# A change to a kernel

A Trainium2 kernel in raw Bass. Each change is traced through the code before it is run; then its result is given, and at the end why.

## The inputs

From the reference program:

~~~python
kernel_name = 'mk_sandwich_d1_jaxref_r8_1c7572'
~~~

The reference program's inputs, by name, type and shape:

~~~text
L0_attn_hidden_states: float32 [2, 1024, 128]
L0_attn_W_basis: float32 [64, 128]
L0_attn_W_v: float32 [128, 128]
L0_attn_b_v: float32 [128]
L0_attn_W_o: float32 [128, 128]
L0_attn_b_o: float32 [128]
L0_ffn_gate_w: float32 [64, 128]
L0_ffn_gate_bias: float32 [64]
L0_ffn_Wg: float32 [64, 88, 128]
L0_ffn_Wu: float32 [64, 88, 128]
L0_ffn_Wd: float32 [64, 128, 88]
L0_ffn_Sg: float32 [176, 128]
L0_ffn_Su: float32 [176, 128]
L0_ffn_Sd: float32 [128, 176]
~~~

## The kernel

This version passes the check below. Parts that the changes do not touch are left out, as marked.

~~~python
from contextlib import ExitStack
import numpy as np
import concourse.bass as bass
from concourse import mybir
F32 = mybir.dt.float32
F32R = mybir.dt.float32r
BF16 = mybir.dt.bfloat16
I32 = mybir.dt.int32
U32 = mybir.dt.uint32
ACT = mybir.ActivationFunctionType
ALU = mybir.AluOpType
AX = mybir.AxisListType
P = 128
# ... lines 14 to 19 left out
TAKEN = -3e38
NO_SCORE = 3e38
PACK = 8
PER_CHUNK = P // PACK
def build(nc, x, w_basis_t, w_v, b_v, w_o_t, b_o, gate_w_t, gate_bias, w_experts, w_shared_up,
# ... lines 25 to 28 left out
    QUADS = TILES // 4
    QPB = seq // 512
    TPB = seq // P
    ROUNDS, SETS = w_experts.shape[0], w_experts.shape[1]
    SHARED, _, TWO_S = w_shared_up.shape
    SROWS = TWO_S // 2
# ... lines 35 to 38 left out
    E = EXPERTS
    GE = E // GROUPS
# ... lines 41 to 47 stand in the diff
    PAIR_TILES = (ST * P * CHOSEN + E * (P - 1)) // P
# ... lines 49 to 55 stand in the diff
    out_tiles = out.rearrange("b (t p) c -> p (b t) c", p=P)
    pair_x = nc.dram_tensor("pair_x", [PAIR_TILES * P, C], F32, kind="Internal").ap()
    pair_y = nc.dram_tensor("pair_y", [PAIR_TILES * P, C], F32, kind="Internal").ap()
    with ExitStack() as ctx:
        early = ExitStack()
        def sb_early(name, shape, dt=F32):
            return early.enter_context(nc.sbuf_tensor(name, shape, dt))
        def sb(name, shape, dt=F32):
            return ctx.enter_context(nc.sbuf_tensor(name, shape, dt))
        def sem(name):
            return ctx.enter_context(nc.semaphore(name))
        ps = ctx.enter_context(nc.psum_tensor("ps", [P, 8, 512], F32))
        ident = sb("ident", [P, P])
# ... lines 69 to 83 left out
        wc_mean = sb("wc_mean", [P, 2])
# ... lines 85 to 90 stand in the diff
        w_raw = sb("w_raw", [P, 2 * SETS, 3 * P])
        w_hi = sb("w_hi", [P, SETS, 2 * P], F32R)
        w_lo = sb("w_lo", [P, SETS, 2 * P], F32R)
        x2_rows = sb("x2_rows", [P, ST, C])
        weights = sb("weights", [P, ST, E])
        place = sb("place", [P, ST, E])
# ... lines 97 to 103 stand in the diff
        f_mv = sb("f_mv", [P, 2, 2])
# ... lines 105 to 132 left out
        xn2 = sb_early("xn2", [P, 4, C])
# ... lines 134 to 147 left out
        left = sb_early("left", [P, 4, E + 1])
# ... lines 149 to 153 left out
        winv = sb_early("winv", [P, 4])
# ... lines 155 to 158 left out
        marks = sb_early("marks", [P, ST, E], BF16)
        before = sb_early("before", [P, P], BF16)
        ones = sb_early("ones", [P, P], BF16)
# ... lines 162 to 172 stand in the diff
        during = ExitStack()
        def sb_during(name, shape):
            return during.enter_context(nc.sbuf_tensor(name, shape, F32))
        pair_in = sb_during("pair_in", [P, 4, 4, C])
        pair_xt = sb_during("pair_xt", [P, 2, 2 * P])
        pair_g = sb_during("pair_g", [P, 2, UNIT_TILES, HID])
# ... lines 179 to 184 stand in the diff
        s_x = [sem(f"x_loaded{q}") for q in range(QUADS)]
# ... lines 186 to 193 left out
        s_dve = sem("dve_step")
# ... lines 195 to 221 left out
        s_xn2 = sem("xn2_ready")
# ... lines 223 to 232 left out
        s_picked = sem("picked_scores_ready")
        s_winv = sem("weight_sum_inverted")
        s_route = sem("route_ready")
# ... lines 236 to 253 left out
        s_down = sem("down_done")
# ... lines 255 to 265 left out
        s_mark = sem("choices_marked")
        s_cnt = sem("counts_psum")
        s_tiles = sem("tiles_counted")
# ... lines 269 to 274 stand in the diff
        s_tab = sem("unit_table_ready")
        s_ysh = sem("shared_y_kept")
        s_yshp = sem("shared_y_turned_psum")
        s_ysht = sem("shared_y_turned")
        s_scat = [sem(f"pairs_scattered{k}") for k in range(CHOSEN)]
# ... lines 280 to 292 left out
        s_half = sem("pairs_halved")
# ... lines 294 to 299 stand in the diff
        def stage(name):
# ... lines 301 to 303 left out
        def stages(names):
            return [stage(name) for name in names.split()]
        PE_ORDER = stages(
# ... lines 307 to 340 stand in the diff
            return 2 + 2 * (r % 2)
        def rows_before(q, r):
            mine = rows_bank(q, r)
            own = range(mine, mine + 1 + q % QPB)
            found = [k for k, (p, n) in enumerate(ROWS[:4 * q + r])
# ... lines 346 to 363 left out
        FIRST = [(q, c, False) for q in range(QUADS) for c in range(SHARED)]
        FIRST += [(q, c, True) for q in DENSE for c in range(SETS)]
        FIRST_STEPS = len(FIRST)
        SHARED_STEPS = QUADS * SHARED
# ... lines 368 to 377 left out
        def is_routed(s):
            return s >= FIRST_STEPS or FIRST[s][2]
        STEPS0 = SHARED_STEPS
        PER_ROUND = len(DENSE) * SETS
        ALL_STEPS = STEPS0 + ROUNDS * PER_ROUND
        LAG = 2
        DEEP = 4
        WD = 2 * P
# ... lines 386 to 395 stand in the diff
            return (1, 0, 7)[u]
        PE_TAIL = stages(
            "Z0 D0 Z1 D1 Z2 D2 Z3 D3 Z4 D4 Z5 D5 Z6 D6 Z7 D7 Z8 T0 D8 Z9 D9 Z10 D10 Z11 D11 T1 "
# ... lines 399 to 410 stand in the diff
            return (1, 6)[u % 2]
        def step_of(r, k):
            return r * PER_ROUND + STEPS0 + k
        def raw_of(r, c):
            return (r * SETS + c) % (2 * SETS)
        def quad_of(k):
            return DENSE[k % 2]
# ... lines 418 to 429 left out
        def x_parts(q):
            if q in SPARSE:
# ... lines 432 to 438 stand in the diff
        FINISH_AT = {at + 5: t for at, t in WEIGH_AT.items()}
        block = ctx.enter_context(nc.Block())
        @block.sync
        def _(sp):
            for n in range(2):
                sp.dma_start(x_sb[:, n, :], x_tiles[:, n, :]).then_inc(s_x0[n], 16)
            for half in range(2):
                sp.dma_start(wb_sb[:, R * half:R * half + R], w_basis_t).then_inc(s_wb, 16)
# ... lines 447 to 507 left out
            for n in range(2 * SETS, BEFORE):
                if n == BEFORE - 3:
                    load_late(len(late))
                    for k in range(CHOSEN):
                        sp.wait_ge(s_scat[k], 16 * ST)
# ... lines 513 to 515 left out
                if n == 2 * SETS:
# ... lines 517 to 523 stand in the diff
            for u in range(BURST):
# ... lines 525 to 527 left out
                sp.wait_ge(s_po, u + 1)
                sp.dma_start(pair_y[2 * P * u:2 * P * u + 2 * P].rearrange("(t p) c -> p t c", p=P),
# ... lines 530 to 543 stand in the diff
            g = nc.gpsimd
            steps = [0]
            def link(ins):
                steps[0] += 1
                ins.then_inc(s_pool, 1)
                pool.wait_ge(s_pool, steps[0])
# ... lines 550 to 571 left out
            def make_rank_constants():
# ... lines 573 to 588 left out
                g.affine_select(out=through[:], in_=through[:], compare_op=ALU.is_ge, fill=0.0,
                                base=0, pattern=[[1, E]], channel_multiplier=-1)
                g.affine_select(out=factor[:], in_=factor[:], compare_op=ALU.is_gt, fill=0.0,
# ... lines 592 to 598 stand in the diff
                if n == 0:
                    pool.wait_ge(s_fill, 16 * (PAIR_TILES // 8))
# ... lines 601 to 606 stand in the diff
                    g.indirect_dma_start(
                        pair_x, bass.IndirectOffsetOnAxis(ap=slots[:, t, k:k + 1], axis=0),
                        x2_rows[:, t, :], None).then_inc(s_scat[k], 16)
            def gather(t):
                if t >= 3:
                    pool.wait_ge(s_red, t - 2)
                for k in range(CHOSEN):
                    if k == 2 and t >= 2:
                        inv_sqrt_sparse(t - 2)
                    g.indirect_dma_start(
                        picked[:, t % 3, k, :], None, pair_y,
                        bass.IndirectOffsetOnAxis(ap=slots[:, t, k:k + 1], axis=0)
                        ).then_inc(s_pick[t % 3], 16)
            def inv_sqrt_sparse(t):
                pool.wait_ge(s_fvar, t + 1)
                own = slice(t % 2, t % 2 + 1)
                link(g.tensor_scalar(f_var[:, own], f_mv[:, t % 2, 1:2], EPS, None, ALU.add))
                g.tensor_tensor(f_rstd[:, own], f_var[:, own], minus_half[:, 0:1],
                                ALU.pow).then_inc(s_frstd, 1)
# ... lines 626 to 668 left out
            def write_route(q):
                pool.wait_ge(s_winv, q + 1)
                if q in SPARSE:
                    g.tensor_tensor(weights[:, 4 * q:4 * q + 4, :], left[:, :, 0:E],
# ... lines 673 to 678 stand in the diff
                                winv[:, :].unsqueeze(2).unsqueeze(3).to_broadcast([P, 4, 2, E]),
                                ALU.mult).then_inc(s_route, 1)
# ... lines 681 to 697 left out
            for what, q, _ in POOL_ORDER:
# ... lines 699 to 723 left out
                elif what == "E":
# ... lines 725 to 737 stand in the diff
            def keep_xn_t(q):
# ... lines 739 to 742 left out
                a.copy(xn_t[:, q % 2, :], ps[:, 0, :]).then_inc(s_xn_t, 1)
            def keep_latent(q):
                own = slice(512 * q, 512 * q + 512)
                act.wait_ge(s_lat, q + 1)
                a.copy(lat_hi[:, own], ps[:, 1, :]).then_inc(s_lhi, 1)
# ... lines 748 to 820 left out
            def gate(k, s, w=512):
                act.wait_ge(s_gate, s + 1)
                bank = ps[:, gate_bank(k), 0:w]
                if is_routed(s):
                    a.activation(bank, bank, ACT.Silu).then_inc(s_gated, 1)
                    return
                if later(s, 2):
                    act.wait_ge(s_hid, s - 1)
                if is_rest(s):
                    a.activation(gated[0:REST, k % 2, :], ps[GATE_AT:GATE_AT + REST, gate_bank(k), :],
                                 ACT.Silu).then_inc(s_gated, 1)
                else:
                    a.activation(gated[:, k % 2, :], bank, ACT.Silu).then_inc(s_gated, 1)
# ... lines 834 to 863 left out
            for what, q, n in ACT_ORDER:
# ... lines 865 to 887 left out
                elif what == "L":
# ... lines 889 to 891 left out
                    n = WD if q == 0 else GATE_AT + REST
                    a.copy(sh_hi[:, q, 0:n], sh_raw[:, q, 0:n]).then_inc(s_shhi, 1)
# ... lines 894 to 903 stand in the diff
                    act.wait_ge(s_pw, 1)
                act.wait_ge(s_pick[b], 16 * CHOSEN * (t // 3 + 1))
                for k in range(CHOSEN):
                    ins = a.activation(picked[:, b, k, :], picked[:, b, k, :], ACT.Copy,
                                       scale=pair_w[:, t, k:k + 1])
# ... lines 909 to 916 stand in the diff
                for i in range(-1, BURST + 1):
                    if 2 <= i + 2 < BURST:
                        keep_pair_x(i + 2)
                    if i + 1 < BURST:
                        pair_gate(i + 1)
# ... lines 922 to 930 stand in the diff
                    burst()
                at = r * PER_ROUND + k
# ... lines 933 to 958 left out
        def _(dve):
            v = nc.vector
            steps = [0]
            def link(ins):
                steps[0] += 1
                ins.then_inc(s_dve, 1)
                dve.wait_ge(s_dve, steps[0])
# ... lines 966 to 1002 left out
            def add_attention(q):
                k = 2 + q % 2
                dve.wait_ge(s_rstd, NORMS.index(("D", q)) + 1)
                for t in range(4):
                    ins = v.scalar_tensor_tensor(
# ... lines 1008 to 1046 left out
            def choose_experts(q):
# ... lines 1048 to 1051 left out
                for t in range(4):
                    ins = v.match_replace(left[:, t, 0:E], top8[:, t, :], masked[:, t, :], TAKEN)
                link(ins)
# ... lines 1055 to 1060 stand in the diff
                dve.wait_ge(s_picked, q + 1)
                link(v.tensor_reduce(wsum[:], left[:], AX.X, ALU.add))
                v.reciprocal(winv[:], wsum[:]).then_inc(s_winv, 1)
# ... lines 1064 to 1077 left out
            def weigh(k, s, q, group, lo=0, w=512):
                dve.wait_ge(s_up, ups_through(s))
                if later(s, 2):
                    dve.wait_ge(s_hid, s - 1)
                v.tensor_tensor(up_w[:, k % 2, 0:w], ps[:, gate_bank(k) + 1, 0:w],
                                route_w[:, group, 512 * dense_at(q) + lo:512 * dense_at(q) + lo + w],
                                ALU.mult).then_inc(s_upw, 1)
            def hidden(k, s, w=512):
                dve.wait_ge(s_upw, weighted(s))
                dve.wait_ge(s_gated, s + 1)
                if later(s, DEEP):
                    dve.wait_ge(s_down, s - (DEEP - 1))
# ... lines 1090 to 1096 stand in the diff
                dve.wait_ge(s_tri, 1)
# ... lines 1098 to 1120 stand in the diff
                v.tensor_copy(unit_at[:, 0:2, 1, :], down[:, 0:2, :])
                v.tensor_copy(unit_at[:, 2:, 1, :], down).then_inc(s_tab, 1)
            def pair_weights(i):
# ... lines 1124 to 1129 stand in the diff
                elif i % 3 == 1:
                    link(tt(found[:], found[:],
# ... lines 1132 to 1134 left out
                if i + 1 == 3 * ST:
                    v.tensor_scalar(pair_w[:], pair_w[:], ROUTED_SCALE, None,
                                    ALU.mult).then_inc(s_pw, 1)
# ... lines 1138 to 1164 left out
            def halve(t):
                b = t % 3
                dve.wait_ge(s_wgt, t + 1)
                tt(picked[:, b, 0:4], picked[:, b, 0:4], picked[:, b, 4:8],
                   ALU.add).then_inc(s_half, 1)
            def sum_pairs(t):
                b, own = t % 3, t % 2
                dve.wait_ge(s_half, t + 1)
                if t >= 2:
                    dve.wait_ge(s_fy, t - 1)
                link(tt(picked[:, b, 0:2], picked[:, b, 0:2], picked[:, b, 2:4], ALU.add))
                tt(total[:, own, :], picked[:, b, 0], picked[:, b, 1], ALU.add).then_inc(s_red, 1)
# ... lines 1177 to 1183 stand in the diff
                v.bn_aggr(f_mv[:, own, :], f_stats[:, own, :]).then_inc(s_fvar, 1)
            def finish(t):
                own = t % 2
# ... lines 1187 to 1189 left out
                tt(x_sb[:, t, :], total[:, own, :], x1_sb[:, t, :], ALU.add).then_inc(s_fy, 1)
            for what, q, n in DVE_ORDER:
# ... lines 1192 to 1234 left out
                    keep_values(q)
# ... lines 1236 to 1243 stand in the diff
                    dve.wait_ge(s_gated, q + 1)
                    dve.wait_ge(s_up, ups_through(q))
                    if q >= DEEP:
                        dve.wait_ge(s_down, q - (DEEP - 1))
                    tt(hid[0:rows, q % DEEP, :], gated[0:rows, q % 2, :], ps[0:rows, bank, :],
                       ALU.mult).then_inc(s_hid, 1)
# ... lines 1250 to 1262 stand in the diff
                    burst()
                at = r * PER_ROUND + k
# ... lines 1265 to 1272 left out
            for what, k, _ in DVE_TAIL:
# ... lines 1274 to 1277 left out
                elif what == "R":
                    split_lo((ROUNDS - 1) * SETS + k)
                elif what == "K":
# ... lines 1281 to 1286 stand in the diff
                    finish(k)
                elif what == "C":
                    load = (ROUNDS * SETS - 1) % (2 * SETS)
                    dve.wait_ge(s_wl[load], 16 * len(range(load, ROUNDS * SETS, 2 * SETS)))
                    rows = w_raw[:, load, WD:WD + P]
# ... lines 1292 to 1306 left out
                elif what == "N":
# ... lines 1308 to 1314 left out
                    for t in range(n):
                        tile = 4 * q + first + t
                        ins = v.scalar_tensor_tensor(
# ... lines 1318 to 1323 left out
        def _(pe):
# ... lines 1325 to 1476 left out
            def gate_up(k, s, q, whi, wlo, lo=0, w=512):
                g = gate_bank(k)
                mhi, mlo, at = x_parts(q)
                cols = slice(at + lo, at + lo + w)
                if later(s, 2):
                    pe.wait_ge(s_hid, s - 1)
                products(ps[:, g, 0:w], whi[:, 0:P], wlo[:, 0:P], mhi[:, cols],
                         mlo[:, cols], True, True).then_inc(s_gate, 1)
                products(ps[:, g + 1, 0:w], whi[:, P:WD], wlo[:, P:WD],
                         mhi[:, cols], mlo[:, cols], True, True).then_inc(s_up, 1)
            def rest_gate_up(s, q):
                n = GATE_AT + REST
                mhi, mlo, at = x_parts(q)
                cols = slice(at, at + 512)
                if later(s, 2):
# ... lines 1492 to 1501 stand in the diff
                for t in range(2):
                    own = slice(P * t, P * t + P)
                    mm = t_.matmul(ps[:, unit_bank(len(UNITS) - 1), own], hid[:, s % DEEP, own], wc[:],
                                   start=False, stop=True, skip_group_check=True)
                mm.then_inc(s_yp, 1)
            def first_weights(s):
                _, c, routed = FIRST[s]
                return (w_hi[:, c, :], w_lo[:, c, :]) if routed else (
                    sh_hi[:, c, :], sh_lo[:, c, :])
            def first_gate_up(s, at):
# ... lines 1512 to 1520 left out
                    banks23_free(at)
# ... lines 1522 to 1528 stand in the diff
                if starts:
# ... lines 1530 to 1535 left out
                        pe.wait_ge(s_eta, turns_through(4 * QUADS))
# ... lines 1537 to 1546 stand in the diff
                    mm = t_.matmul(ps[0:E, 6, 0:1], marks[:, t, :], ones[:, 0:1], start=t == 0,
                                   stop=t + 1 == ST)
# ... lines 1549 to 1572 stand in the diff
                    pe.wait_ge(s_tab, 1)
# ... lines 1574 to 1581 stand in the diff
                for _ in range(n):
                    t_.matmul(ps[:, 6, 0:P], ident[:], ident[:], start=True, stop=True)
            keep_busy(8)
            for at, (what, q, n) in enumerate(PE_ORDER):
# ... lines 1586 to 1614 left out
                    first_gate_up(q, at)
# ... lines 1616 to 1622 stand in the diff
                    pe.wait_ge(s_pin[g % 4], 16 * (g // 4 + 1))
                if u >= 1:
                    pe.wait_ge(s_px, u)
                for t in range(UNIT_TILES):
                    mm = t_.transpose(ps[:, 4, P * t:P * t + P],
                                      pair_in[:, g % 4, 2 * (u % 2) + t, :], ident[:])
                mm.then_inc(s_pxp, 1)
# ... lines 1630 to 1635 left out
            def pair_gate_up(u, at):
# ... lines 1637 to 1648 left out
                mm.then_inc(s_pgu, 1)
            def turn_pair_hidden(u):
# ... lines 1651 to 1653 left out
                for t in range(UNIT_TILES):
                    mm = t_.transpose(ps[0:HID, 5, P * t:P * t + P],
                                      pair_h[:, u % 2, t, :], ident[:])
                mm.then_inc(s_php, 1)
# ... lines 1658 to 1664 stand in the diff
                for t in range(UNIT_TILES):
                    mm = t_.matmul(ps[:, pair_bank(u), P * t:P * t + P],
                                   pair_ht[:, u % 2, P * t:P * t + P], rows[:, bass.ds(at[t], C)],
                                   start=True, stop=True)
                mm.then_inc(s_pdn, 1)
            def dense_down(s):
                if s < FIRST_STEPS:
# ... lines 1672 to 1678 stand in the diff
                turn_pairs(1)
                for s in lagged:
                    dense_down(s)
                for b in range(3):
                    pe.wait_ge(s_late[b], 16 * len(range(b, 2 * ROUNDS + 2 * PACK, 3)))
# ... lines 1684 to 1695 left out
                pe.wait_ge(s_px, BURST)
                pe.wait_ge(s_pht, BURST)
            for r, k in ROUND_STEPS:
                s = step_of(r, k)
                c = k // 2
# ... lines 1701 to 1711 stand in the diff
                if what == "Z":
                    q, c, lo, w = LAST[k]
                    if q == DENSE[0]:
                        wait_w_lo(pe, (ROUNDS - 1) * SETS + c)
                    gate_up(k, LAST_S + k, q, w_hi[:, c, :], w_lo[:, c, :], lo, w)
                elif what == "D":
                    kd = k - LAG
                    if kd == len(LAST) - 1:
                        last_down(LAST_S + kd)
                    elif kd < 0:
# ... lines 1722 to 1731 stand in the diff
                    pe.wait_ge(s_yt, k + 1)
                    q, first, n = UNITS[k]
                    for t in range(n):
                        mm = t_.matmul(ps[:, unit_bank(k), P * t:P * t + P],
# ... lines 1736 to 1738 left out
                    if k + 1 < len(UNITS):
                        mm.then_inc(s_yp, 1)
def kernel(L0_attn_hidden_states, L0_attn_W_basis, L0_attn_W_v, L0_attn_b_v, L0_attn_W_o,
# ... lines 1742 to 1745 left out
    E, I, H = L0_ffn_Wg.shape
# ... lines 1747 to 1749 left out
    down = (np.asarray(L0_ffn_Wd).reshape(sets, PER_CHUNK, H, rounds, PACK)
            .transpose(3, 0, 1, 4, 2).reshape(rounds, sets, P, H))
# ... lines 1752 to 1774 left out
~~~

## The check

Each version is built for the chip and then run in the instruction-level simulator with its race detector on. The run must end, and the outputs must be finite and agree with the reference within bounds. A version can fail by a data race, a semaphore race, a deadlock, NaN or inf, wrong values, a read of memory that it has not written, or a refusal by the build. The simulator fills memory that was never written with NaN and refuses most reads of bytes that still belong to an earlier tile. The race detector takes semaphore waits and drains, with what follows from them, as order. Queue order serves between TensorE's matmuls and transposes, except in the row-tile case below; on another engine it does not order a compute instruction's write after an earlier compute instruction's read, whatever the distance. It also counts as data races, when nothing orders them, two engines on one PSUM bank and 32-partition quadrant, reads included; two matmuls from different row tiles of one tiling mode into one bank and quadrant; and two Pool instructions in which different Q7 cores both read or both write the same 16 partitions, the cores being counted from each operand's start partition. A wait on an engine's compute instruction covers its earlier compute instructions. Most reads of SBUF or PSUM bytes last written under another tensor's name are refused, padding included.

## Change 1, to the kernel above

~~~diff
--- before.py
+++ after.py
@@ -41,7 +41,11 @@
     assert C == P and QPB == 2 and SETS * PER_CHUNK == E and QUADS == 4
     SPARSE = (0, 1)
     DENSE = (2, 3)
-    ST = 4 * len(SPARSE)
+    MIXED = DENSE[0]
+    EXTRA = 1
+    LO = P * EXTRA
+    ST = 4 * len(SPARSE) + EXTRA
+    ROUTED = len(SPARSE) + 1
     CHOSEN = TOP_GROUPS * GE // 4
     HID = ROUNDS * PACK
     UNIT_TILES = 2
@@ -49,7 +53,8 @@
     BURST = -(-PAIR_TILES // UNIT_TILES)
     PAIR_TILES = BURST * UNIT_TILES
     BURST_AFTER = 4
-    assert CHOSEN == 8 and PAIR_TILES <= P
+    TABLE = 160
+    assert CHOSEN == 8 and PAIR_TILES <= TABLE and BURST % 4 == 0 and MIXED == len(SPARSE)
     def dense_at(q):
         return q - DENSE[0]
     x_tiles = x.rearrange("b (t p) c -> p (b t) c", p=P)
@@ -85,6 +90,7 @@
         hid = sb("hid", [P, 4, 512])
         up_w = sb("up_w", [P, 2, 512])
         y_t = sb("y_t", [P, 2, 512])
+        y_mixed = sb("y_mixed", [P, LO])
         x_hi = sb("x_hi", [P, len(DENSE) * 512], F32R)
         x_lo = sb("x_lo", [P, len(DENSE) * 512], F32R)
         route_w = sb("route_w", [P, SETS, len(DENSE) * 512])
@@ -97,7 +103,6 @@
         chosen = sb("chosen", [P, ST, CHOSEN])
         slots = sb("slots", [P, ST, CHOSEN], U32)
         pair_w = sb("pair_w", [P, ST, CHOSEN])
-        found = sb("found", [P, CHOSEN, E])
         unit_at = sb("unit_at", [1, BURST + 2, 2, UNIT_TILES], I32)
         shared_y = sb("shared_y", [P, ST, C])
         f_stats = sb("f_stats", [P, 2, 6])
@@ -162,11 +167,11 @@
         tile_before = sb_early("tile_before", [E, E], BF16)
         through = sb_early("through", [E, E], BF16)
         factor = sb_early("factor", [E, 2], BF16)
-        tile_no = sb_early("tile_no", [E, P])
+        tile_no = sb_early("tile_no", [E, PAIR_TILES])
         tile_start = sb_early("tile_start", [E, ST])
         over = sb_early("over", [E, ST])
         tiles_of = sb_early("tiles_of", [E, 1], BF16)
-        passed = sb_early("passed", [E, P], BF16)
+        passed = sb_early("passed", [E, PAIR_TILES], BF16)
         early.close()
         gu_w = sb("gu_w", [P, ROUNDS, SETS * 2 * P + P])
         down_w = sb("down_w", [HID, E, C])
@@ -179,6 +184,7 @@
         pair_h = sb_during("pair_h", [P, 2, UNIT_TILES, HID])
         pair_ht = sb_during("pair_ht", [HID, 2, 2 * P])
         pair_out = sb_during("pair_out", [P, 4, UNIT_TILES, C])
+        found = sb_during("found", [P, CHOSEN, E])
         during.close()
         picked = sb("picked", [P, 3, CHOSEN, C])
         total = sb("total", [P, 2, C])
@@ -269,6 +275,7 @@
         s_rank = sem("ranks_psum")
         s_slots = sem("slots_ready")
         s_place = sem("places_ready")
+        s_more = sem("more_ranks_psum")
         s_end = sem("tile_ends_psum")
         s_pass = sem("passed_ready")
         s_unit = sem("unit_table_psum")
@@ -294,6 +301,7 @@
         s_red = sem("pairs_summed")
         s_wgt = sem("pairs_weighed")
         s_pw = sem("pair_weights_ready")
+        s_wmix = sem("mixed_weights_ready")
         s_fvar = sem("sparse_variance_ready")
         s_frstd = sem("sparse_rstd_ready")
         s_fy = sem("sparse_y_ready")
@@ -307,34 +315,36 @@
             "P0 Q0 K0 A00 V0 P1 A01 A02 T00 Q1 A03 T02 C00 C01 T04 T06 A10 C02 C03 A11 P2 T10 "
             "V1 A12 A13 T11 Q2 T12 T13 C10 C11 P3 T14 A20 V2 Q3 T15 T16 A21 T17 C12 C13 T20 "
             "A22 A23 E0 V3 F0 T22 A30 C20 T24 A31 T26 C21 T30 A32 T31 C22 C23 T32 T33 C30 A33 "
-            "E1 T34 F1 T35 C31 T36 Z0 T37 C32 C33 Z1 D0 E2 F2 D1 Z2 X0 E3 F3 Z3 X1 D2 G2 Z4 X2 D3 "
-            "Z5 D4 Z6 N20 X3 D5 N21 Z7 Z8 D6 G3 Z9 D7 Z10 D8 N30 D9 N31 Z11 Z12 D10 Z13 D11 "
+            "E1 T34 F1 T35 C31 T36 Z0 T37 C32 C33 Z1 D0 E2 F2 D1 Z2 E3 F3 Z3 X0 D2 X1 Z4 D3 X2 X3 G2 "
+            "Z5 D4 Z6 N20 X4 D5 N21 Z7 Z8 D6 G3 Z9 D7 Z10 D8 N30 D9 N31 Z11 Z12 D10 Z13 D11 "
             "Z14 D12 Z15 D13 "
         )
         ACT_ORDER = stages(
             "P0 Q0 K0 A00 P1 A01 T00 Q1 T02 A02 A03 C01 T04 T06 A10 R0 C03 A11 T10 P2 T11 A12 "
             "T12 T13 Q2 C11 P3 A13 T14 T15 Q3 T16 T17 Y0 A20 A21 C13 R1 E0 T20 A22 R2 F0 A23 "
             "L0 L1 T22 T24 A30 T26 C21 A31 T30 C23 T31 Y1 T32 T33 A32 E1 T34 F1 T35 A33 C31 Z0 "
-            "T36 T37 Y2 C33 Z1 E2 F2 Y3 O0 Z2 E3 F3 Z3 R3 G2 Z4 O1 Z5 Z6 N20 N21 Z7 Z8 G3 Z9 "
+            "T36 T37 Y2 C33 Z1 E2 F2 Y3 O0 Z2 E3 F3 Z3 R3 G2 Z4 O1 Z5 Z6 N20 O2 N21 Z7 Z8 G3 Z9 "
             "Z10 N30 N31 Z11 Z12 Z13 R4 Z14 R5 Z15 R6 "
         )
         DVE_ORDER = stages(
             "S0 P0 S1 B0 B1 Q0 K0 A00 V0 A01 A02 S2 A03 Q1 A10 S3 A11 A12 V1 A13 U0 Q2 A20 X0 "
             "V2 A21 Q3 A22 A23 U1 V3 X1 A30 F0 A31 H0 A32 J0 I0 L0 O0 U2 M0 A33 X2 F1 H1 J1 Z0 "
-            "I1 L1 O1 Z1 U3 X3 M1 F2 H2 Y0 Z2 J2 F3 I2 O2 M2 Y1 Z3 G2 H3 J3 Z4 Y2 Z5 I3 O3 "
-            "M3 Y3 Z6 Z7 Z8 G3 Z9 Z10 Z11 Z12 Z13 R4 Z14 R5 Z15 R6 "
+            "I1 L1 O1 Z1 U3 X3 M1 F2 H2 Z2 J2 F3 I2 L2 O2 M2 Y0 Z3 Y1 Y2 G2 H3 J3 Z4 Y3 Z5 I3 O3 "
+            "M3 Y4 Z6 Z7 Z8 G3 Z9 Z10 Z11 Z12 Z13 R4 Z14 R5 Z15 R6 "
         )
         POOL_ORDER = stages(
             "B0 S1 P1 S2 P2 S3 D0 K0 P3 X0 R0 D1 R1 R2 F0 X1 L0 L1 E0 J0 D2 M0 F1 X2 J1 E1 D3 "
             "X3 F2 M1 E2 J2 R3 F3 M2 E3 I0 J3 I1 M3 "
-            + " ".join(f"I{n}" for n in range(2, 32))
+            + " ".join(f"I{n}" for n in range(2, 4 * ST))
         )
         ROWS = [(q, r) for q in range(QUADS) for r in range(4)]
         TURNS = [(q, 2 * r + h) for q, r in ROWS for h in range(1 + (4 * (q % QPB) + r) // 4)]
         def turns_through(row):
             return sum(4 * q + n // 2 <= row for q, n in TURNS)
         def normed(q, t):
-            return x2_rows[:, 4 * q + t, :] if q in SPARSE else xn2[:, t, :]
+            return x2_rows[:, 4 * q + t, :] if 4 * q + t < ST else xn2[:, t, :]
+        def dense_columns(q):
+            return (LO, 512 - LO) if q == MIXED else (0, 512)
         def rows_bank(q, r):
             if q % QPB == 0:
                 return 2 + r
@@ -386,10 +396,10 @@
         def gate_bank(k):
             return 4 if k % 2 == 0 else 2
         LAST_S = ALL_STEPS - PER_ROUND
-        LAST = [(q, c, 0, 512 if q == DENSE[0] else 256)
+        LAST = [(q, c, *((LO, 512 - LO) if q == MIXED else (0, 256)))
                 for pair in ((0, 1), (2, 3)) for q in DENSE for c in pair]
         LAST += [(DENSE[1], c, 256, 256) for c in range(SETS)]
-        UNITS = [(q, 0, 4) for q in DENSE[:-1]] + [(DENSE[-1], lo, 2) for lo in (0, 2)]
+        UNITS = [(MIXED, EXTRA, 4 - EXTRA)] + [(DENSE[-1], lo, 2) for lo in (0, 2)]
         def unit_step(u):
             return (5, 7, 11)[u]
         def unit_bank(u):
@@ -399,12 +409,14 @@
             "D12 T2 D13 "
         )
         ACT_TAIL = stages(
-            "Z0 Z1 R3 K7 Z2 Z3 Z4 Z5 Z6 Z7 O0 Z8 Z9 O1 Z10 Z11 P0 Y1 Y2 "
+            "Z0 Z1 R3 Z2 Z3 Z4 K7 Z5 Z6 Z7 O0 Z8 Z9 O1 Z10 K8 Z11 P0 Y1 Y2 "
         )
         DVE_TAIL = stages(
-            "W6 Z0 Z1 V6 R3 Z2 K7 Z3 V7 Z4 C0 Z5 Z6 Z7 Z8 S0 Z9 N0 Z10 Z11 O2 N1 N2 "
+            "Z0 H6 Z1 R3 U6 Z2 W6 Z3 Z4 C0 Z5 Z6 K7 Z7 V6 Z8 S0 Z9 N0 Z10 Z11 O2 N1 N2 K8 V7 V8 "
         )
-        POOL_TAIL = stages("Y0 ")
+        POOL_TAIL = stages(
+            "G0 G1 G2 G3 G4 G5 G6 G7 G8 Y0 I7 I8 "
+        )
         def acc_bank(q):
             return (6, 7, 0, 7)[q]
         def pair_bank(u):
@@ -432,7 +444,9 @@
                 return xs_hi, xs_lo, 512 * q
             return x_hi, x_lo, 512 * dense_at(q)
         ROUND_STEPS = [(r, k) for r in range(1, ROUNDS - 1) for k in range(PER_ROUND)]
-        WEIGH_AT = {(BURST_AFTER + 1) * PER_ROUND + 7 + 5 * t: t for t in range(ST - 1)}
+        WEIGH_AT = {(BURST_AFTER + 1) * PER_ROUND + 8 + (21 * t) // 4: t for t in range(ST)}
+        WEIGH_AT = {at: t for at, t in WEIGH_AT.items() if at < (ROUNDS - 1) * PER_ROUND}
+        IN_STEPS = len(WEIGH_AT)
         HALVE_AT = {at + 1: t for at, t in WEIGH_AT.items()}
         SUM_AT = {at + 2: t for at, t in WEIGH_AT.items()}
         MOMENTS_AT = {at + 3: t for at, t in WEIGH_AT.items()}
@@ -517,7 +531,7 @@
                     sp.wait_ge(s_fill, 16 * (PAIR_TILES // 8))
                     sp.wait_ge(s_rw, SETS * len(DENSE))
                     sp.wait_ge(s_tab, 1)
-                    sp.wait_ge(s_ysh, 2)
+                    sp.wait_ge(s_ysh, ROUTED)
                     sp.wait_ge(s_slots, ST)
                 load_late(3)
             load_pairs(4)
@@ -530,14 +544,19 @@
                              pair_out[:, u % 4]).then_inc(s_ps[u % 4], 16)
             for n in range(BEFORE, ROUNDS * SETS):
                 reload(n)
-            for t in range(ST):
+            def store_sparse(t):
                 sp.wait_ge(s_fy, t + 1)
                 sp.dma_start(out_tiles[:, t, :], x_sb[:, t, :]).then_inc(s_out, 16)
+            for t in range(ST - 3):
+                store_sparse(t)
             for u, (q, first, n) in enumerate(UNITS):
                 for t in range(4 * q + first, 4 * q + first + n, n if u + 1 < len(UNITS) else 1):
                     tiles = slice(t, t + (n if u + 1 < len(UNITS) else 1))
                     sp.wait_ge(s_y, u + 1 + t - (4 * q + first))
                     sp.dma_start(out_tiles[:, tiles, :], x_sb[:, tiles, :]).then_inc(s_out, 16)
+                if u < 2:
+                    store_sparse(ST - 3 + u)
+            store_sparse(ST - 1)
             sp.wait_ge(s_out, 16 * (ST + len(UNITS) + UNITS[-1][2] - 1))
         @block.gpsimd
         def _(pool):
@@ -592,7 +611,7 @@
                                 base=E - 1, pattern=[[0, 2]], channel_multiplier=-1)
                 g.iota(tile_start[:], pattern=[[P, ST]], base=0, channel_multiplier=0,
                        allow_small_or_imprecise_dtypes=True)
-                g.iota(tile_no[:], pattern=[[1, P]], base=0, channel_multiplier=0,
+                g.iota(tile_no[:], pattern=[[1, PAIR_TILES]], base=0, channel_multiplier=0,
                        allow_small_or_imprecise_dtypes=True).then_inc(s_tri, 1)
             def scatter(n):
                 t, half = n // 4, n % 4
@@ -601,6 +620,8 @@
                     pool.wait_ge(s_xn2, len(SPARSE))
                 if half == 0:
                     pool.wait_ge(s_slots, t + 1)
+                    if t == 4 * len(SPARSE):
+                        pool.wait_ge(s_xn2, ROUTED)
                 for k in (2 * half, 2 * half + 1):
                     if t >= 1:
                         pool.wait_ge(s_scat[k], 16 * t)
@@ -673,6 +694,10 @@
                                     winv[:, :].unsqueeze(2).to_broadcast([P, 4, E]),
                                     ALU.mult).then_inc(s_route, 1)
                     return
+                if q == MIXED:
+                    g.tensor_tensor(weights[:, 4 * q:ST, :], left[:, 0:EXTRA, 0:E],
+                                    winv[:, 0:EXTRA].unsqueeze(2).to_broadcast([P, EXTRA, E]),
+                                    ALU.mult).then_inc(s_wmix, 1)
                 if dense_at(q) >= 1:
                     pool.wait_ge(s_rtp, dense_at(q))
                 g.tensor_tensor(route[:], left[:, :, 0:E].unsqueeze(2).to_broadcast([P, 4, 2, E]),
@@ -725,13 +750,13 @@
                     low_part(q)
             for b in range(4):
                 pool.wait_ge(s_ps[b], 16 * (BURST // 4))
-            for t in range(ST):
-                gather(t)
-            for t in range(ST - 2, ST):
-                inv_sqrt_sparse(t)
             for what, k, _ in POOL_TAIL:
                 if what == "Y":
                     inv_sqrt(len(NORMS) + k, 2 + k % 2)
+                elif what == "G":
+                    gather(k)
+                elif what == "I":
+                    inv_sqrt_sparse(k)
         @block.scalar
         def _(act):
             a = nc.scalar
@@ -894,10 +919,13 @@
                 elif what == "R":
                     split_hi(q)
                 elif what == "Z":
-                    gate(q, q)
+                    gate(q, q, w=dense_columns(FIRST[q][0])[1] if is_routed(q) else 512)
                 elif what == "O":
                     act.wait_ge(s_down, SHARED * q + SHARED)
-                    a.copy(y_t[:, q, :], ps[:, acc_bank(q), :]).then_inc(s_ysh, 1)
+                    if q == MIXED:
+                        a.copy(y_mixed[:], ps[:, acc_bank(q), 0:LO]).then_inc(s_ysh, 1)
+                    else:
+                        a.copy(y_t[:, q, :], ps[:, acc_bank(q), :]).then_inc(s_ysh, 1)
             def weigh_pairs(t):
                 b = t % 3
                 if t == 0:
@@ -909,8 +937,9 @@
                 ins.then_inc(s_wgt, 1)
             def turned_shared(q):
                 act.wait_ge(s_yshp, q + 1)
-                a.copy(shared_y[:, 4 * q:4 * q + 4, :].rearrange("p t c -> p (t c)"),
-                       ps[:, 6, :]).then_inc(s_ysht, 1)
+                n = EXTRA if q == MIXED else 4
+                a.copy(shared_y[:, 4 * q:4 * q + n, :].rearrange("p t c -> p (t c)"),
+                       ps[:, 6, 0:P * n]).then_inc(s_ysht, 1)
             def burst():
                 keep_pair_x(0)
                 keep_pair_x(1)
@@ -922,9 +951,9 @@
                     if i >= 1:
                         keep_pair_y(i - 1)
             for r, k in ROUND_STEPS:
-                gate(k, step_of(r, k))
-                if (r, k) in ((1, 0), (1, 4)):
-                    turned_shared(k // 4)
+                gate(k, step_of(r, k), w=dense_columns(quad_of(k))[1])
+                if (r, k) in ((1, 0), (1, 4), (2, 0)):
+                    turned_shared(2 * (r - 1) + k // 4)
                 if k % 2 == 1:
                     split_hi(r * SETS + 3 + k // 2)
                 if (r, k) == (BURST_AFTER, PER_ROUND - 1):
@@ -1055,6 +1084,8 @@
             def pick_scores(q):
                 if q:
                     dve.wait_ge(s_route, q)
+                if q == MIXED:
+                    dve.wait_ge(s_mark, q + 1)
                 v.scalar_tensor_tensor(out=left[:, :, 0:E], in0=left[:, :, 0:E], scalar=TAKEN,
                                        in1=scores[:, q % 2], op0=ALU.is_equal, op1=ALU.mult).then_inc(s_picked, 1)
             def sum_weights(q):
@@ -1090,7 +1121,8 @@
                 v.tensor_tensor(hid[:, s % DEEP, 0:w], ps[:, gate_bank(k), 0:w], up_w[:, k % 2, 0:w],
                                 ALU.mult).then_inc(s_hid, 1)
             def mark(q):
-                v.tensor_scalar(marks[:, 4 * q:4 * q + 4, :], left[:, :, 0:E], TAKEN, None,
+                n = EXTRA if q == MIXED else 4
+                v.tensor_scalar(marks[:, 4 * q:4 * q + n, :], left[:, 0:n, 0:E], TAKEN, None,
                                 ALU.is_equal).then_inc(s_mark, 1)
             def count_tiles():
                 dve.wait_ge(s_cnt, 1)
@@ -1098,23 +1130,27 @@
                 link(v.tensor_scalar(over[:], tile_start[:], ps[0:E, 6, 0:1], None, ALU.is_lt))
                 link(v.tensor_reduce(over[:, 0:1], over[:], AX.X, ALU.add))
                 v.tensor_copy(tiles_of[:], over[:, 0:1]).then_inc(s_tiles, 1)
-            def give_slots():
-                dve.wait_ge(s_rank, 1)
-                link(v.scalar_tensor_tensor(out=place[:].rearrange("p t e -> p (t e)"),
-                                            in0=ps[:, 6, :], scalar=1.0,
-                                            in1=marks[:].rearrange("p t e -> p (t e)"),
-                                            op0=ALU.add, op1=ALU.mult))
-                for t in range(ST):
+            def give_slots(more):
+                dve.wait_ge(s_more if more else s_rank, 1)
+                tiles = slice(4 * len(SPARSE), ST) if more else slice(0, 4 * len(SPARSE))
+                n = tiles.stop - tiles.start
+                v.scalar_tensor_tensor(out=place[:, tiles, :].rearrange("p t e -> p (t e)"),
+                                       in0=ps[:, 6, 0:E * n], scalar=1.0,
+                                       in1=marks[:, tiles, :].rearrange("p t e -> p (t e)"),
+                                       op0=ALU.add, op1=ALU.mult).then_inc(s_place, 1)
+                dve.wait_ge(s_place, 2 if more else 1)
+                for t in range(tiles.start, tiles.stop):
                     ins = v.max(chosen[:, t, :], place[:, t, :])
                 link(ins)
-                v.tensor_scalar(slots[:], chosen[:], -1.0, None, ALU.add).then_inc(s_slots, ST)
+                v.tensor_scalar(slots[:, tiles, :], chosen[:, tiles, :], -1.0, None,
+                                ALU.add).then_inc(s_slots, n)
             def find_passed():
                 dve.wait_ge(s_end, 1)
                 v.tensor_scalar(passed[:], tile_no[:], ps[0:E, 6, 0:1], None,
                                 ALU.is_ge).then_inc(s_pass, 1)
             def keep_units():
                 dve.wait_ge(s_unit, 1)
-                gate, down = [ps[0:1, 6, P * i:P * i + PAIR_TILES].rearrange("p (u t) -> p u t", t=UNIT_TILES)
+                gate, down = [ps[0:1, 6, TABLE * i:TABLE * i + PAIR_TILES].rearrange("p (u t) -> p u t", t=UNIT_TILES)
                               for i in (1, 2)]
                 v.tensor_copy(unit_at[:, 0:BURST, 0, :], gate)
                 v.tensor_copy(unit_at[:, BURST:, 0, :], gate[:, 0:2, :])
@@ -1124,6 +1160,7 @@
                 t = i // 3
                 if i == 0:
                     dve.wait_ge(s_route, len(SPARSE))
+                    dve.wait_ge(s_wmix, 1)
                 if i % 3 == 0:
                     link(tt(found[:], place[:, t, :].unsqueeze(1).to_broadcast([P, CHOSEN, E]),
                             chosen[:, t, :].unsqueeze(2).to_broadcast([P, CHOSEN, E]), ALU.is_equal))
@@ -1177,7 +1214,7 @@
             def moments(t):
                 own = t % 2
                 if t == 0:
-                    dve.wait_ge(s_ysht, len(SPARSE))
+                    dve.wait_ge(s_ysht, ROUTED)
                 dve.wait_ge(s_red, t + 1)
                 link(tt(total[:, own, :], total[:, own, :], shared_y[:, t, :], ALU.add))
                 link(v.bn_stats(f_stats[:, own, :], total[:, own, :]))
@@ -1236,8 +1273,8 @@
                 elif what == "Z" and is_routed(q):
                     quad, c, _ = FIRST[q]
                     dve.wait_ge(s_rw, SETS * (dense_at(quad) + 1))
-                    weigh(q, q, quad, c)
-                    hidden(q, q)
+                    weigh(q, q, quad, c, *dense_columns(quad))
+                    hidden(q, q, dense_columns(quad)[1])
                 elif what == "Z":
                     rows = REST if is_rest(q) else P
                     bank = gate_bank(q) + (0 if is_rest(q) else 1)
@@ -1250,13 +1287,16 @@
                 elif what == "L":
                     mark(q)
                 elif what == "Y":
-                    (count_tiles, give_slots, find_passed, keep_units)[q]()
+                    if q in (1, 2):
+                        give_slots(q == 2)
+                    else:
+                        (count_tiles, None, None, find_passed, keep_units)[q]()
                 elif what == "R":
                     split_lo(q)
             for r, k in ROUND_STEPS:
                 s = step_of(r, k)
-                weigh(k, s, quad_of(k), k // 2)
-                hidden(k, s)
+                weigh(k, s, quad_of(k), k // 2, *dense_columns(quad_of(k)))
+                hidden(k, s, dense_columns(quad_of(k))[1])
                 if k % 2 == 1:
                     split_lo(r * SETS + 3 + k // 2)
                 if (r, k) == (BURST_AFTER, PER_ROUND - 1):
@@ -1281,6 +1321,10 @@
                     halve(k)
                     sum_pairs(k)
                     moments(k)
+                elif what == "H":
+                    halve(k)
+                elif what == "U":
+                    sum_pairs(k)
                 elif what == "W":
                     moments(k)
                 elif what == "V":
@@ -1492,10 +1536,12 @@
                     pe.wait_ge(s_hid, s - 1)
                 products(ps[0:n, gate_bank(s), :], sh_hi[:, 1, 0:n], sh_lo[:, 1, 0:n],
                          mhi[:, cols], mlo[:, cols], True, True).then_inc(s_gate, 1)
-            def down(s, q, weights_, n, start=False, stop=False, lo=0, w=512):
+            def down(s, q, weights_, n, start=False, stop=False, lo=0, w=512, bank=None):
                 pe.wait_ge(s_hid, s + 1)
-                t_.matmul(ps[:, acc_bank(q) if lo == 0 else 6, 0:w], weights_[0:n, WD:WD + P],
-                          hid[0:n, s % DEEP, 0:w], start=start, stop=stop).then_inc(s_down, 1)
+                own = ps[:, acc_bank(q), lo:lo + w] if bank is None else ps[:, bank, 0:w]
+                t_.matmul(own, weights_[0:n, WD:WD + P],
+                          hid[0:n, s % DEEP, 0:w], start=start, stop=stop or (q == MIXED and lo > 0),
+                          skip_group_check=q == MIXED and lo > 0).then_inc(s_down, 1)
             def last_down(s):
                 pe.wait_ge(s_wc, 1)
                 pe.wait_ge(s_hid, s + 1)
@@ -1522,7 +1568,7 @@
                 if is_rest(s):
                     rest_gate_up(s, q)
                 else:
-                    gate_up(s, s, q, *first_weights(s))
+                    gate_up(s, s, q, *first_weights(s), *(dense_columns(q) if routed else (0, 512)))
             def first_down(s):
                 q, c, routed = FIRST[s]
                 starts = not routed and c == 0
@@ -1537,10 +1583,13 @@
                     else:
                         pe.wait_ge(s_ysh, 2)
                 raw = w_raw[:, c, :] if routed else sh_raw[:, c, :]
+                if routed and (q, c) == (MIXED, 0):
+                    pe.wait_ge(s_ysh, ROUTED)
+                lo, w = dense_columns(q) if routed else (0, 512)
                 down(s, q, raw, REST if is_rest(s) else P, start=starts,
-                     stop=q in SPARSE and c + 1 == SHARED)
+                     stop=q in (*SPARSE, MIXED) and (routed or c + 1 == SHARED), lo=lo, w=w)
             def count_choices():
-                pe.wait_ge(s_mark, len(SPARSE))
+                pe.wait_ge(s_mark, ROUTED)
                 pe.wait_ge(s_tri, 1)
                 pe.wait_ge(s_ysh, 1)
                 for t in range(ST):
@@ -1549,24 +1598,42 @@
                 mm.then_inc(s_cnt, 1)
             def rank_choices():
                 pe.wait_ge(s_tiles, 1)
+                n = 4 * len(SPARSE)
                 flat = marks[:].rearrange("p t e -> p (t e)")
-                t_.matmul(ps[:, 6, :], before[:], flat, start=True, stop=False)
+                t_.matmul(ps[:, 6, :], before[:], flat[:, 0:E * n], start=True, stop=False)
                 t_.matmul(ps[:, 6, :], tiles_of[:, 0:1].to_broadcast([E, P]),
-                          tile_before[:, :].unsqueeze(1).to_broadcast([E, ST, E]),
+                          tile_before[:, :].unsqueeze(1).to_broadcast([E, n, E]),
                           start=False, stop=True)
-                for d in range(1, ST):
-                    mm = t_.matmul(ps[:, 6, E * d:E * ST], ones[:], flat[:, 0:E * (ST - d)],
+                for d in range(1, n):
+                    mm = t_.matmul(ps[:, 6, E * d:E * n], ones[:], flat[:, 0:E * (n - d)],
                                    start=False, stop=True, skip_group_check=True)
                 mm.then_inc(s_rank, 1)
+            def rank_more():
+                pe.wait_ge(s_place, 1)
+                n = 4 * len(SPARSE)
+                flat = marks[:].rearrange("p t e -> p (t e)")
+                own = ps[:, 6, 0:E * EXTRA]
+                t_.matmul(own, before[:], flat[:, E * n:E * ST], start=True, stop=False)
+                t_.matmul(own, tiles_of[:, 0:1].to_broadcast([E, P]),
+                          tile_before[:, :].unsqueeze(1).to_broadcast([E, EXTRA, E]),
+                          start=False, stop=True)
+                for t in range(n):
+                    mm = t_.matmul(own, ones[:],
+                                   marks[:, t, :].unsqueeze(1).to_broadcast([P, EXTRA, E]),
+                                   start=False, stop=True, skip_group_check=True)
+                for d in range(1, EXTRA):
+                    mm = t_.matmul(ps[:, 6, E * d:E * EXTRA], ones[:], flat[:, E * n:E * (ST - d)],
+                                   start=False, stop=True, skip_group_check=True)
+                mm.then_inc(s_more, 1)
             def tile_ends():
-                pe.wait_ge(s_slots, ST)
+                pe.wait_ge(s_place, 2)
                 t_.matmul(ps[0:E, 6, 0:1], through[:], tiles_of[:], start=True,
                           stop=True).then_inc(s_end, 1)
             def tabulate_units():
                 pe.wait_ge(s_pass, 1)
                 for i in range(2):
-                    mm = t_.matmul(ps[0:1, 6, P * i + P:P * i + 2 * P], factor[:, i:i + 1], passed[:],
-                                   start=True, stop=True)
+                    mm = t_.matmul(ps[0:1, 6, TABLE * (i + 1):TABLE * (i + 1) + PAIR_TILES],
+                                   factor[:, i:i + 1], passed[:], start=True, stop=True)
                 mm.then_inc(s_unit, 1)
             def turn_shared(q):
                 if q == 0:
@@ -1574,8 +1641,9 @@
                 else:
                     pe.wait_ge(s_ysht, q)
                 pe.wait_ge(s_ysh, q + 1)
-                for t in range(4):
-                    mm = t_.transpose(ps[:, 6, P * t:P * t + P], y_t[:, q, P * t:P * t + P], ident[:])
+                rows = y_mixed if q == MIXED else y_t[:, q]
+                for t in range(EXTRA if q == MIXED else 4):
+                    mm = t_.transpose(ps[:, 6, P * t:P * t + P], rows[:, P * t:P * t + P], ident[:])
                 mm.then_inc(s_yshp, 1)
             pe.wait_ge(s_const, 1)
             def keep_busy(n):
@@ -1616,7 +1684,7 @@
                 elif what == "D":
                     first_down(q)
                 elif what == "X":
-                    (count_choices, rank_choices, tile_ends, tabulate_units)[q]()
+                    (count_choices, rank_choices, rank_more, tile_ends, tabulate_units)[q]()
             def turn_pairs(u):
                 g = u // 2
                 if u % 2 == 0:
@@ -1658,7 +1726,7 @@
             def pair_down(u, at):
                 pe.wait_ge(s_pht, u + 1)
                 if u < 2:
-                    pe.wait_ge(s_ysht, len(SPARSE))
+                    pe.wait_ge(s_ysht, ROUTED)
                 else:
                     pe.wait_ge(s_po, u - 1)
                 rows = down_w[:, :, :].rearrange("k e h -> k (e h)")
@@ -1672,7 +1740,9 @@
                     first_down(s)
                 else:
                     k = (s - STEPS0) % PER_ROUND
-                    down(s, quad_of(k), w_raw[:, raw_of((s - STEPS0) // PER_ROUND, k // 2), :], P)
+                    lo, w = dense_columns(quad_of(k))
+                    down(s, quad_of(k), w_raw[:, raw_of((s - STEPS0) // PER_ROUND, k // 2), :], P,
+                         lo=lo, w=w)
             def burst(lagged):
                 pe.wait_ge(s_hid, lagged[0] + 1)
                 turn_pairs(0)
@@ -1701,11 +1771,11 @@
                 after = r == BURST_AFTER + 1 and k < LAG
                 if k % 2 == 0:
                     wait_w_lo(pe, r * SETS + c)
-                gate_up(k, s, quad_of(k), w_hi[:, c, :], w_lo[:, c, :])
+                gate_up(k, s, quad_of(k), w_hi[:, c, :], w_lo[:, c, :], *dense_columns(quad_of(k)))
                 if not after:
                     dense_down(s - LAG)
-                if (r, k) in ((1, 1), (1, 5)):
-                    turn_shared(k // 4)
+                if (r, k) in ((1, 1), (1, 5), (2, 1)):
+                    turn_shared(2 * (r - 1) + k // 4)
                 if (r, k) == (BURST_AFTER, PER_ROUND - 1):
                     burst([s - LAG + 1 + n for n in range(LAG)])
             for what, k, _ in PE_TAIL:
@@ -1722,10 +1792,11 @@
                         dense_down(LAST_S + kd)
                     else:
                         q, c, lo, w = LAST[kd]
-                        if lo and c == 0:
+                        upper = q != MIXED and lo > 0
+                        if upper and c == 0:
                             pe.wait_ge(s_po, BURST)
-                        down(LAST_S + kd, q, w_raw[:, raw_of(ROUNDS - 1, c), :], P, start=(lo > 0 and c == 0),
-                             stop=(c == SETS - (2 if lo else 1)), lo=lo, w=w)
+                        down(LAST_S + kd, q, w_raw[:, raw_of(ROUNDS - 1, c), :], P, start=upper and c == 0,
+                             stop=(c == SETS - (2 if upper else 1)), lo=lo, w=w, bank=6 if upper else None)
                 elif what == "T":
                     if k == 0:
                         pe.wait_ge(s_center, 1)
~~~

### Trace

1. Hunks in order.
- ST becomes 9 (tile 8 of quad MIXED=2 joins the sparse path); LO=128, ROUTED=3; TABLE=160 with a new assert.
- New `y_mixed` [P,128]; `found` moves from `sb` to `sb_during`; `tile_no`, `passed` widen to PAIR_TILES columns; new `s_more`, `s_wmix`.
- PE/ACT/DVE/POOL orders: X0..X4, ACT O2, DVE L2 and Y0..Y4, Pool I up to 35; `normed` by tile number; `dense_columns`.
- LAST, UNITS, the ACT, DVE and Pool tail lists; WEIGH_AT respaced and cut.
- SP: `s_ysh` wait to 3, `store_sparse` interleaved.
- Pool: iota width, `s_xn2` wait for tile 8, extra `weights` write with `s_wmix`, gathers moved into POOL_TAIL.
- ACT: `gate` width, bank 0 copy into `y_mixed`, `turned_shared(2)` from bank 6.
- DVE: `s_mark` wait in `pick_scores`, `mark(2)`, `give_slots(more)` on `s_place`, table offsets, `s_wmix`, `s_ysht` 3, tail H and U.
- PE: `down` into columns lo.. of the accumulator bank, `first_down`, `count_choices`, `rank_more`, `tile_ends`, `tabulate_units`, `turn_shared(2)`, `pair_down`, tail `upper`.

2. Constants. The old `flat` filled `ps[:, 6, :]`, 512 = 8·E, so E=64, SETS=4, PER_ROUND=8, CHOSEN=8. PAIR_TILES = (9·128·8 + 64·127)//128 = 17344//128 = 135, BURST=68, PAIR_TILES=136; 68%4=0, 136≤160, 136//8=17. The assert holds. The table takes columns 160..295 and 320..455 of bank 6, inside 512 and disjoint. Per expert at most 9 tiles and ends up to 136 stay exact in bf16.

3. ROUNDS from the old code. Old tails weigh K7 in the tail and run `W6`, `V6` there. Old WEIGH_AT is 47+5t, so t=6 is 77, SUM 79, MOMENTS 80 in the tail. Steps therefore end at 79 and (ROUNDS−1)·8 = 80. New WEIGH_AT: 48, 53, 58, 63, 69, 74, 79, then 84 and 90 are cut. Tile 6: halve at 80, sum at 81, moments 82, all beyond the steps, and DVE_TAIL carries H6, U6, W6, V6. Tile 5 finishes at 79. ACT K7, K8 and DVE K7, K8, V7, V8 cover the rest. Every tile 0..8 is served once.

4. Pool tail: G0..G8, Y0, I7, I8. `gather(t)` calls `inv_sqrt_sparse(t-2)` for t=2..8, giving 0..6; I7, I8 complete it, so `s_frstd` counts in order. G7 waits `s_red`≥5 (sum at 71); G8 waits `s_red`≥6 (sum at 76), then `s_fvar`≥7 from W6. Can W6 be stuck behind something needing Pool? Before it DVE has Z0, H6, Z1, R3, U6, Z2; H6 needs `s_wgt`≥7 from ACT step 79; U6 waits `s_fy`≥5. None needs G8. ACT K7 needs G7 complete, whose inv_sqrt(5) needs moments at 77. DVE K7 waits `s_fy`≥6 (step 79). V6 needs inv_sqrt(6), inside G8. Y0 waits on S0, N0 waits Y0, ACT K8 needs G8, I7 needs K7, DVE K8 waits `s_fy`≥7 (V6), V7 and V8 follow. No cycle appears.

5. `total[own]` reuse: K8 writes `total[:,0]`, last read by V6, closed by `wait_ge(s_fy, t - 1)` = 7. `f_mv[:,0]` written by K8 was read by Pool's inv_sqrt(6), ordered through V6's wait and `s_fy`≥7; the wait lines of `finish` are left out. `f_var[:,1]` in I7 against inv_sqrt(5): `s_fvar`≥8 follows `s_fy`≥6, which follows finish(5). Ordered.

6. SP stores: tiles 0..5, unit 0 (tiles 9..11, one DMA), tile 6, unit 1, tile 7, unit 2 as two DMAs, tile 8. Count 9+1+1+2 = 13 = ST + 3 + 2 − 1. Tile 7 waits V7, which precedes nothing that needs SP. The final wait is met.

7. `left` for q=2. DVE order is I2, L2, O2. `choose_experts` links its writes; `mark(2)` reads `left[:,0:1]`; `pick_scores(2)` overwrites it after `wait_ge(s_mark, 3)`, the third increment being L2. Closed. `write_route(2)` adds a Pool read of `left`, `winv` before the `route` write; `s_route` on the later instruction covers the earlier one for the next DVE writer. Both read partitions 0..127 with the same core mapping. `dense_at(2)`=0, so no wait lies between them and none is needed. `pair_weights` waits `s_wmix`≥1 before reading `weights[:,8]`.

8. Bank 6 chain. X0 waits `s_mark`≥3; Y0 reads; X1 waits `s_tiles`; Y1 reads and increments `s_place` to 1; X2 waits 1 and writes columns 0..63; Y2 waits `s_more`, increments to 2; X3 waits 2; Y3; X4 waits `s_pass`; Y4. Does the removed `s_slots` wait on `tile_ends` leave a gap? `s_place`≥2 covers the last bank read. `s_place` was declared already; whether omitted lines increment it is left out. `s_slots` goes 0→8→9; waits t+1 for t<8 are met by the single +8, and 9 by the +1.

9. Order between the queues. PE: Z3, X0, D2, X1, Z4, D3, X2, X3, G2. DVE: L2, O2, M2, Y0, Z3, Y1, Y2, G2. X0 needs L2, behind Z2, J2, F3, I2, all served by PE items before X0. Y0 needs X0; X1 needs Y0; Z4 waits `s_hid`≥3; D3 needs DVE Z3, after Y0; X2 needs Y1; X3 needs Y2; DVE G2 follows PE G2. DVE Y3 needs X3, X4 needs Y3, which sits after DVE Z4 and before Z5. PE Z6 waits `s_hid`≥5 (Z4), so X4 is reachable. No deadlock in the printed waits.

10. Ranks for tile 8: `before`·marks[8], plus the tile offset, plus column sums of tiles 0..7. With `start=True` first, the Trainium skill, PSUM — Partial Sum Buffer, states the bits of the bank are cleared and then set on the written columns; later matmuls add on columns 0..63. Correct. `range(1, EXTRA)` is empty.

11. Bank 0 for MIXED. With SHARED=2, steps 4 and 5 write all 512 columns, D4 with start. ACT O2 waits `s_down`≥6 (D5) and reads columns 0..127. The first routed down, step 8 = (2,0), waits `s_ysh`≥3 before writing 128..511, so the bank is not shared. ACT O2 lies after N20 and before N21; PE D5 precedes N21, and X4 before it needs only DVE Y3. Routed downs use `start=False`, adding onto the shared part. Tail `upper` is false for MIXED, so `bank=None`; q=3 with lo=0 writes `lo:lo+w` = 0:256 as before. The tail reads of unit 0 are left out.

12. `turn_shared(2)` at (2,1) waits `s_ysht`≥2 and `s_ysh`≥3; ACT copies at its (2,0) after `gate`. Does PE (2,1) need anything behind that ACT wait? `gate_up` waits hid of (1,7); `dense_down(s-2)` the same; `wait_w_lo` is at even k only. This matches the (1,4)/(1,5) spacing and resolves. Bank 6 is next used by `pair_down`, waiting `s_ysht`≥3.

13. `found` now aliases early buffers and, after `during.close()`, `picked`/`total`. The Pool gathers follow `s_ps` waits on all burst stores. Where `pair_weights(i)` is placed is left out; its 27 calls end in `s_pw`, and DVE's burst feeds those stores. Its first write is a full overwrite under its own name. Its order against the last users of the early bytes cannot be formed. Growth is about 3.5 KiB per partition, offset by 2 KiB moved; the total is not printed.

14. `normed(2,0)` moves to `x2_rows[:,8]`; the scatter waits `s_xn2`≥3. The writer's write-after-read waits are left out.

15. No fault follows from the printed lines. The riskiest new accesses are the routed write to bank 0 beside O2's read, closed by `pe.wait_ge(s_ysh, ROUTED)`, and the aliased `found`, whose placement is unseen. The forecast is a pass.

Verdict before the run: it passes the check (chance of passing: 66 in 100).

### Result

The version passed the check.

## Why change 1 passed

A near version failed with a data race:

~~~text
RaceCondition: Single-core race (core 0)
WRITE(left) without proper synchronization with prior op READ(left) which is DVE instruction #211, but this WRITE is only synchronized with DVE instructions through #210.
Prior Instruction I-2965 : DVE TensorScalarPtr wait:S[dve_step]>=42 out=[dt.bfloat16@marks_set+512:[[576, 128], [1, 64]]] in=[dt.float32@left_set:[[260, 128], [1, 64]], -300000000000000000000000000000000000000] op0=AluOpType.is_equal reverse0=False op1=AluOpType.bypass reverse1=False apply_transpose=False is_tensor_scalar_addr=False is_scalar_tensor_tensor=False is_tensor_tensor_scan=False negate_second_output=False  update:S[choices_marked]++1
[cut]
~~~

From that version to this one:

~~~diff
--- before.py
+++ after.py
@@ -1085,4 +1085,6 @@
                 if q:
                     dve.wait_ge(s_route, q)
+                if q == MIXED:
+                    dve.wait_ge(s_mark, q + 1)
                 v.scalar_tensor_tensor(out=left[:, :, 0:E], in0=left[:, :, 0:E], scalar=TAKEN,
                                        in1=scores[:, q % 2], op0=ALU.is_equal, op1=ALU.mult).then_inc(s_picked, 1)
@@ -1539,5 +1541,6 @@
                 own = ps[:, acc_bank(q), lo:lo + w] if bank is None else ps[:, bank, 0:w]
                 t_.matmul(own, weights_[0:n, WD:WD + P],
-                          hid[0:n, s % DEEP, 0:w], start=start, stop=stop).then_inc(s_down, 1)
+                          hid[0:n, s % DEEP, 0:w], start=start, stop=stop or (q == MIXED and lo > 0),
+                          skip_group_check=q == MIXED and lo > 0).then_inc(s_down, 1)
             def last_down(s):
                 pe.wait_ge(s_wc, 1)
@@ -1585,5 +1588,5 @@
                 lo, w = dense_columns(q) if routed else (0, 512)
                 down(s, q, raw, REST if is_rest(s) else P, start=starts,
-                     stop=q in SPARSE and c + 1 == SHARED, lo=lo, w=w)
+                     stop=q in (*SPARSE, MIXED) and (routed or c + 1 == SHARED), lo=lo, w=w)
             def count_choices():
                 pe.wait_ge(s_mark, ROUTED)
~~~

The tightest place is `left` for the mixed quad. The change puts `L2 O2` next to each other in DVE_ORDER. `mark(2)` reads `left[:, 0:n, 0:E]` with n = EXTRA, and `pick_scores(2)` then overwrites `left[:, :, 0:E]` in place on the same engine. The check's rule decides it: outside TensorE, queue order does not order a compute instruction's write after an earlier compute instruction's read. The closing line is `if q == MIXED: dve.wait_ge(s_mark, q + 1)`, a wait for 3, met only by L2 after L0 and L1.

The near version lacks that line, and its message matches. The other lines that differ change only the `stop` and `skip_group_check` flags of TensorE matmuls and do not touch `left`. The prior read I-2965 increments `choices_marked` and writes `marks_set+512` with steps `[[576, 128], [1, 64]]`: 576 = 9·64 and 512 = 8·64, so tile 8, which is `mark(2)`. The write is synchronized only through DVE #210, while the read is #211. The message is cut before naming the writer. The one printed write to `left` between L2 and the wait `s_picked` ≥ 3 in `sum_weights(2)`, which covers #211 for everything after it, is the `scalar_tensor_tensor` of `pick_scores(2)`. Its other wait, `s_route` ≥ 2, comes from Pool's `write_route(1)`, which waits only for `s_winv` ≥ 2 from M1, earlier than L2.

The earlier kernel had no `L2`. Its pairs `L0 O0` and `L1 O1` stand adjacent in both versions. The pass is a simulator result; a chip run is not run.

The trace in hindsight. Step 7 decided it: "`pick_scores(2)` overwrites it after `wait_ge(s_mark, 3)`, the third increment being L2", the very line the near version lacked. The final ranking in step 15 named bank 0 and `found` as riskiest instead. Two statements of step 13 do not follow from the printed sizes. `found` is allocated after at least 16,384 bytes per partition of other `sb_during` buffers (`pair_in`, `pair_xt`, `pair_ht`, `pair_out`), while `picked` and `total` take 13,312 together, so if these start where `pair_in` started they end before `found`. The printed buffers grow by about 2.3 KiB per partition, not 3.5. Several steps rested on left-out lines or inference: step 3 (ROUNDS from the old tails), step 5 (waits of `finish`), step 8 (other users of `s_place`), step 11 (SHARED=2 assumed, tail reads of unit 0), step 13 (placement of `pair_weights`, space total), step 14 (waits of the `x2_rows` writer). The pass settles these doubts for the simulator: the build fits, `s_place` counts cleanly, and `found` races with nothing."}

To carry over. When a change adds a stage that reads a buffer directly before a stage on the same engine, outside TensorE, that overwrites it in place, check that a wait or an explicit drain orders the writer after the read; here it is the wait on the reader's own semaphore at the new count. A wait on another engine's semaphore covers only what preceded that increment.
